# A change to a kernel

A Trainium2 kernel in raw Bass. Each change is traced through the code before it is run; then its result is given, and at the end why.

## The inputs

From the reference program:

~~~python
kernel_name = 'mk_xattn_ffn_d1_seqx_r2_6bf6b0'
~~~

The reference program's inputs, by name, type and shape:

~~~text
x: float32 [32, 512, 512]
ctx_1024: float32 [32, 512, 512]
L0_ffn_W_exp: float32 [512, 2048]
L0_ffn_b_exp: float32 [2048]
L0_ffn_up_weights: float32 [11, 1024, 2, 2]
L0_ffn_up_bias: float32 [2048]
L0_ffn_down_weights: float32 [11, 1024, 2, 2]
L0_ffn_W_con: float32 [2048, 512]
L0_ffn_b_con: float32 [512]
L0_ffn_down_bias: float32 [512]
~~~

## The kernel

This version passes the check below. Parts that the changes do not touch are left out, as marked.

~~~python
import concourse.bass as bass
from concourse import mybir
from contextlib import ExitStack
def xattn_ffn_program(nc, x_in, ctx_in, w_exp, b_exp, up_w, up_bias, down_w, w_con, b_con, down_bias, out):
    f32 = mybir.dt.float32
    f32r = mybir.dt.float32r
    i32 = mybir.dt.int32
    ALU = mybir.AluOpType
    ACT = mybir.ActivationFunctionType
    P = 128
    B, S, D = x_in.shape
    H = w_exp.shape[1]
    KD = D // P
    KH = H // P
# ... lines 15 to 21 left out
    J = 4
# ... lines 23 to 28 left out
    NM = 7
    RING = 8
    PER = NP * NM
    NX = 16
    MOVES = G * G
    XPOS = (0, 1, 4, 2, 5, 3, 6)
    XORDER = (0, 1, 3, 5, 2, 4, 6)
    W2_APART = 0
    W2_W1F = {1: 2, 2: 10, 3: 4, 4: 12, 6: 6, 7: 14}
    W2_DIRECT = {8: (0, 1), 9: (1, 0), 10: (1, 1), 11: (0, 0)}
    W2_NEXT_X = {13: 0, 14: 1, 5: 2, 12: 3}
# ... lines 40 to 46 stand in the diff
    NPRE = len(W1_ORDER)
    def token_rows(a):
        return a.rearrange("b s d -> (b s) d").rearrange("(g t j i) d -> g t i j d", g=G, t=T, j=J, i=Q)
    x_rows, ctx_rows, out_rows = token_rows(x_in), token_rows(ctx_in), token_rows(out)
    w1_dram = nc.dram_tensor("w1_products", (PER, P, 4 * P), f32, kind="Internal").ap()
    late_dram = nc.dram_tensor("w1_folded", (2, P, (NP - NPRE) * D), f32, kind="Internal").ap()
    up_dram = nc.dram_tensor("up_low_folded", (KH, P, D), f32, kind="Internal").ap()
    w2_dram = nc.dram_tensor("w2_split", (NP, P, 2, 2, D), f32, kind="Internal").ap()
    es = ExitStack()
    with es:
        def sb(name, shape, dt=f32, stack=es):
            return stack.enter_context(nc.sbuf_tensor(name, shape, dt))
        def sem(name):
            return es.enter_context(nc.semaphore(name))
        fold = ExitStack()
        wexp = sb("wexp", [P, KD, H], stack=fold)
        WT = sb("WT", [P, KH, D], stack=fold)
        wcon = sb("wcon", [P, KH, D], stack=fold)
        Z = sb("Z", [P, KH, D], stack=fold)
        HX = sb("HX", [P, 2, R, P], stack=fold)
        LX = sb("LX", [P, 2, KH, P], stack=fold)
        half = sb("half", [P, KH * P // 2], stack=fold)
        sel = sb("sel", [P, HIGH + 2, 2, P], stack=fold)
        fold.close()
        over = ExitStack()
        W1f = sb("W1f", [P, KH, KD, P], stack=over)
        w1_first = sb("w1_first", [P, 3, 2, 2 * P], f32r, stack=over)
        sb("gap_wt", [P, 20 * P], stack=over)
        csrc_a = sb("csrc_a", [P, 32 * P], f32r, stack=over)
        csrc_b = sb("csrc_b", [P, 32 * P], f32r, stack=over)
        sb("gap_wcon", [P, 80 * P], stack=over)
        parts_up = sb("parts_up", [P, 8 * P], f32r, stack=over)
        sb("gap_hx", [P, 60 * P], stack=over)
        sel_parts = sb("sel_parts", [P, 2, 2, P], f32r, stack=over)
        top_sel = sb("top_sel", [P, 4, 2, P], f32r, stack=over)
        stmp = sb("stmp", [P, 2, 4, 2 * P], stack=over)
        over.close()
        sums = ExitStack()
        sb("gap_next_x", [P, 304 * P], stack=sums)
        w2x = sb("w2x", [P, 4, 2, D], f32r, stack=sums)
        sums.close()
        folded = ExitStack()
        low_folded = sb("low_folded", [P, KH, D], stack=folded)
        folded.close()
        early = ExitStack()
        w2s = sb("w2s", [P, KH, D], f32r, stack=early)
        early.close()
        ghi = sb("ghi", [P, 2, 4, J * P], f32r)
        glo = sb("glo", [P, 2, 4, J * P], f32r)
        raw = sb("raw", [P, 2, KD, J * P])
        w1r = sb("w1r", [P, RING, 2, 2 * P], f32r)
        w2r = sb("w2r", [P, 2, 2, 2, D], f32r)
        g32 = sb("g32", [P, 4, J * P])
        st = sb("st", [P, 3, J * P])
# ... lines 101 to 109 stand in the diff
        kvT = sb("kvT", [P, D // Q, Q])
        decay = sb("decay", [P, D])
        bias_row = sb("bias_row", [P, D])
        ident = sb("ident", [P, P])
        scr = sb("scr", [P, 8 * P])
        carry = sb("carry", [P, D // Q])
# ... lines 116 to 159 left out
        ps = [es.enter_context(nc.psum_tensor(f"ps{i}", [P, 512], f32)) for i in range(8)]
        ps_a, ps_b, ps_c, ps_yb = ps[0:4]
        ps_ya = ps[4:8]
        end_bank = (ps_yb, ps_a, ps_c, ps_b)
        ps_f = ps[5:8]
# ... lines 165 to 186 left out
        coef_spread = sem("coef_spread")
# ... lines 188 to 190 left out
        yb_step = sem("yb_step")
        gelu_even_ready = sem("gelu_even_ready")
        bias_columns_ready = sem("bias_columns_ready")
        rank_matrix_ready = sem("rank_matrix_ready")
        gelu_ranked = sem("gelu_ranked")
        gelu_bias_ready = sem("gelu_bias_ready")
# ... lines 197 to 204 stand in the diff
        wsum_ready = sem("wsum_ready")
        top_spread = sem("top_spread")
        top_zeroed = sem("top_zeroed")
        top_sel_ready = sem("top_sel_ready")
        sel_padded = sem("sel_padded")
        lanes_ready = sem("lanes_ready")
# ... lines 211 to 246 left out
        xhi_ready = sem("xhi_ready")
        xlo_ready = sem("xlo_ready")
# ... lines 249 to 270 left out
        FOLD = [("WT", k, "dve" if k in (1, 3) else "act") for k in range(KH)]
        FOLD += [("low_up", k, "act") for k in range(KH)]
        FOLD += [("high_up", r, "act") for r in range(12)]
        FOLD += [("bcol", 0, "act")]
        FOLD += [("high_up", r, "act") for r in range(12, R)]
        FOLD += [("turn_high", q, "act") for q in range(R // 4)]
        FOLD += [("high_dn", r, "act") for r in range(4)]
        FOLD += [("bias_low", 0, "act")]
        FOLD += [("high_dn", r, "act") for r in range(4, 8)]
        FOLD += [("bias_turn", 0, "act")]
        FOLD += [("high_dn", r, "act") for r in range(8, R - 3)]
        FOLD += [("tokens", i, "act") for i in range(2)]
# ... lines 283 to 296 stand in the diff
            who, count = kept_count[fold_at(kind, i)]
# ... lines 298 to 303 stand in the diff
        LOW_PLACE = [(0, 448), (0, 384), (0, 256), (0, 0), (1, 0), (2, 0)]
        HIGH_PLACE = [(4, 448), (4, 384), (4, 256), (4, 0)]
        LOWS = LOW - 1
        WHOLE = range(2)
        PARTED = range(LOWS - 2, LOWS)
        PARTS = len(PARTED) + 1
# ... lines 310 to 324 left out
        UP_DONE = LOWS + HIGH
        ALL_DONE = 2 * UP_DONE
# ... lines 327 to 341 left out
        def kept(kind, i, bank):
            whole = bank[:, :]
# ... lines 344 to 351 left out
            if kind == "bias_low":
                return bias_by_block, bank[0:KH, 0:P]
# ... lines 354 to 363 left out
            if kind == "tokens":
                return raw[:, i // J, :, :].rearrange("p c (g j i) -> p c g j i", g=G, j=J)[:, :, :, i % J, :],\
                    whole.rearrange("p (c g i) -> p c g i", c=KD, g=G)
            assert kind == "back"
            return wcon[:, i, :], whole
        def w2_slot(i):
            slot = W2_USE[i][0]
            if slot in W2_W1F:
                return w2s[:, W2_W1F[slot]:W2_W1F[slot] + 2, :]
            if slot in W2_DIRECT:
                par, kk = W2_DIRECT[slot]
                return w2r[:, par, kk, :, :]
            if slot == W2_APART:
                return w2s[:, 1:NP + 2:NP, :]
            return w2x[:, W2_NEXT_X[slot], :, :]
# ... lines 379 to 413 left out
        def late_source(m):
            if m < 2:
                return late_top[:, 2 * m * P:2 * (m + 1) * P]
            return late_low[:, 2 * P:4 * P] if m == NM - 1 else late_sum[:, m - 2, :]
        def late_number(p, m):
            return (p - NPRE) * NM + m + 1
        def late_in_slot(slot, before=PER):
            return len([n for n in range(NPRE * NM, before) if n % RING == slot])
# ... lines 422 to 462 left out
        def _(sp):
# ... lines 464 to 476 left out
            for k in range(KH):
                who, count = kept_count[fold_at("low_up", k)]
                sp.wait_ge(fold_kept[who], count)
# ... lines 480 to 488 left out
            sp.wait_ge(coef_spread, spread_count(1, LOWS - 1))
# ... lines 490 to 501 left out
            def store_w1(n):
                p = W1_ORDER[n]
                for g, (m0, m1) in enumerate(GROUPS):
                    sp.wait_ge(w1_lo, NG * n + g + 1)
                    sp.dma_start(w1_dram[p * NM + m0:p * NM + m1].rearrange("m p n -> p m n"),
                                 w1_stage(n, g).rearrange("p m a n -> p m (a n)").bitcast(f32))\
                      .then_inc(w1_store_of(n, g)[0], NX)
            def store_w2(i):
                k = W2_ORDER[i]
                who, count = kept_count[fold_at("low_dn", i)]
                sp.wait_ge(fold_kept[who], count)
                to, src = w2_dram[k % NP, :, k // NP], w2_slot(i)
                if W2_USE[i][0] != W2_APART:
                    to, src = to.rearrange("p a d -> p (a d)"), src.rearrange("p a d -> p (a d)")
                sp.dma_start(to, src.bitcast(f32)).then_inc(w2_stored[W2_USE[i][0]], NX)
# ... lines 517 to 524 left out
            sp.wait_ge(w1_stored[0][0], NX)
            load_w1(RING - 1, RING - 1)
            store_w1(3)
            for i in range(5):
                store_w2(i)
            def load_late(p):
# ... lines 531 to 538 stand in the diff
                sp.dma_start(late_top[:, :], late_dram[0][:, cols]).then_inc(late_loaded, NX)
                sp.dma_start(late_low[:, :], late_dram[1][:, cols]).then_inc(late_loaded, NX)
            def store_late(p, ms):
                for m in ms:
                    n = p * NM + m
                    sp.wait_ge(late_lo_ready, late_number(p, m))
                    sp.dma_start(w1_dram[n], w1r[:, n % RING, :, :].rearrange("p a n -> p (a n)").bitcast(f32))\
                      .then_inc(late_kept[n % RING], NX)
            def refill(u, p, m, last):
                n = p * NM + m + RING
                if last and n >= PER:
                    return
                if u == 0 and NPRE * NM <= n < PER:
# ... lines 552 to 554 left out
                sp.wait_ge(m_done, u * PER + (p * NM + m + 1))
# ... lines 556 to 569 left out
            def body(u, par, first, last):
# ... lines 571 to 574 left out
                for p in range(NP):
# ... lines 576 to 578 left out
                    for m in range(NM):
# ... lines 580 to 583 left out
                        if first and p >= NPRE and m == 2:
                            store_late(p, range(4, NM))
# ... lines 586 to 590 left out
                        if first and p == 0 and m in (2, 3, 4):
                            store_w2(3 + m)
                        if first and p == 0 and m == 4:
                            sp.wait_ge(fold_made, fold_at("tokens", 2 * J - 1) + 1)
                            load_tokens(kv, 0, ctx_rows, u * 2 + 2, ctx_loaded[0])
                        if first and p == 0 and m == NM - 1:
# ... lines 597 to 604 stand in the diff
                            sp.wait_ge(xlo_ready, (u + 1) * NM)
                            load_tokens(raw[:, 1, :, :], 0, ctx_rows, u * 2 + 3, ctx_loaded[1])
                        if p == 1 and m == 2 and not first:
                            store(u - 1, 1 - par)
                        if go and p == 1 and m == 5:
                            if first:
# ... lines 611 to 613 left out
                        if go and p == 4 and m < G:
                            if m == 0:
                                sp.wait_ge(xlo_ready, (u + 1) * NM)
# ... lines 617 to 632 left out
        def _(pool):
            nc.gpsimd.memset(ident[:, :], 0.0).then_inc(ident_zero, 1)
            pool.wait_ge(ident_zero, 1)
            nc.gpsimd.affine_select(out=ident[:, :], in_=ident[:, :], compare_op=ALU.not_equal, fill=1.0, base=0,
# ... lines 637 to 674 left out
            pool.wait_ge(fold_made, fold_at("low_up", KH - 1) + 1)
            nc.gpsimd.memset(top_parts[1].bitcast(f32), 0.0).then_inc(top_zeroed, 1)
            def high_matrix(dn):
                pool.wait_ge(path_product, ALL_DONE if dn else UP_DONE)
                pool.wait_ge(mask_ready, 1)
                if dn:
                    pool.wait_ge(coef_spread, ALL_DONE)
# ... lines 682 to 770 left out
            pool.wait_ge(m_done, NM - 2)
            pool.wait_ge(bias_row_ready, 1)
            add_bias(1, 1, xs[0])
            pool.wait_ge(m_done, NM)
# ... lines 775 to 787 left out
            def late_lo(p, ms):
                for m in ms:
                    slot = (p * NM + m) % RING
# ... lines 791 to 794 left out
            def body_first(x):
# ... lines 796 to 815 left out
                late_lo(NPRE + 3, range(NM))
# ... lines 817 to 828 left out
                pool.dma_start(out_rows[g, end * 2], xs[end % 2][Q * g:Q * g + Q, 0:J, :]).then_inc(last_stored, NX)
        @block.scalar
        def _(act):
            load_coefs(act, up_w, 0)
            load_top(act, up_w, 0)
            act.dma_start(bias_rows[0:KH, :], b_exp.rearrange("(k p) -> k p", p=P)).then_inc(bias_loaded, NX)
# ... lines 835 to 849 stand in the diff
            def square(u, h):
                act.wait_ge(ctx_loaded[h], (u + 1) * (G * NX))
                act.activation(ctx_rows_of(h), ctx_rows_of(h), ACT.Square).then_inc(squared, 1)
            def coefs_hi(dn, stage):
                act.wait_ge(low_loaded[dn], LOW_LOADS * NX)
                act.wait_ge(parts_zeroed[dn], 1)
                act.activation(low_part(dn, stage, 0), low_whole(dn, stage), ACT.Copy).then_inc(coef_hi, 1)
            def normalise(j):
                act.wait_ge(shift_step, 3)
                act.wait_ge(x1_ready, J)
                act.activation(kv[:, j, :], xs[0][:, j, :], ACT.Identity, bias=shift[:, 0, j:j + 1],
                               scale=rstd2[:, j:j + 1]).then_inc(xn_ready, 1)
            def weights_hi(n, groups=range(NG)):
# ... lines 863 to 866 left out
                for g in groups:
                    if g == 2:
                        act.wait_ge(wsum_ready, 4 * n + 4)
                    stored, count = w1_store_of(n, g)
                    wait(act, stored, count * NX)
                    act.activation(w1_stage(n, g)[:, :, 0, :], w1_group(n, g), ACT.Copy).then_inc(w1_hi, 1)
            def tokens_hi(u, m, first):
                if not first:
                    act.wait_ge(m_done, u * PER + (m + 1 - NM))
                if m in (0, 1):
                    if first:
                        wait_kept(act, "tokens", J - 1)
                    else:
                        act.wait_ge(xT_moved[0], moved_by(u))
                elif m == 5:
                    if first:
                        wait_kept(act, "tokens", 2 * J - 1)
                    else:
                        act.wait_ge(xT_moved[1], moved_by(u))
                else:
                    act.wait_ge(xsum_ready, u * 4 + {3: 1, 4: 2, 2: 3, 6: 4}[m])
                act.activation(xop[:, XPOS[m], 0, :, :], x_source(m), ACT.Copy).then_inc(xhi_ready, 1)
            def top_hi(dn):
                act.wait_ge(top_loaded[dn], NX)
                act.wait_ge(top_zeroed, dn + 1)
                act.activation(top_part(dn, 0), top_whole(dn), ACT.Copy).then_inc(coef_hi, 1)
            act.wait_ge(ident_ready, 1)
            act.activation(scr[:, 1016:1024], ident[:, 0:8], ACT.Gelu)
# ... lines 895 to 913 left out
            for e in range(E):
                last = act.activation(HX[:, 0, :, :].rearrange("p r (k e) -> p r k e", e=E)[:, :, :, e],
                                      high_full.rearrange("p (r k) -> p r k", r=R), ACT.Copy, scale=same_e[:, e:e + 1])
            last.then_inc(high_matrix_ready, 1)
            for r in range(R):
# ... lines 919 to 926 stand in the diff
                    normalise((r - 9) // 2)
            for q in range(R // 4):
                fold_step("turn_high", q)
            weights_hi(0)
            for r in range(3):
                fold_step("high_dn", r)
            act.wait_ge(high_matrix_ready, 2)
            act.activation(rank_matrix.rearrange("p (r e) -> p r e", e=E), rank_major(ident[:, :]), ACT.Copy)\
# ... lines 935 to 947 left out
            for i in range(2):
                fold_step("tokens", i)
            for r in range(13, R):
                fold_step("high_dn", r)
            for i in range(2, J):
                fold_step("tokens", i)
            weights_hi(3)
            for q in range(KH // 4):
                fold_step("turn_low", q)
            for k in range(4):
                fold_step("back", k)
            for k in range(4, 10):
# ... lines 960 to 985 stand in the diff
                    act.activation(st[:, i, :], bank[:, :], ACT.Copy).then_inc(copied, 1)
                def gelu_summed(p, q, k):
                    act.wait_ge(h_ready, u * (NP * 3) + (p * 3 + q + 1))
                    act.activation(g32[:, q, :], g32[:, q, :], ACT.Gelu, bias=gelu_bias[:, k:k + 1])\
                       .then_inc(gelu_ready, 1)
                def gelu_direct(p, q, k):
                    act.wait_ge(m_done, u * PER + (p * NM + NM))
# ... lines 993 to 996 left out
                def round_g(p, q, n):
# ... lines 998 to 1000 left out
                    act.activation(ghi[:, p % 2, q, :], g32[:, q, :], ACT.Copy).then_inc(ghi_ready, 1)
                def late_hi(p, ms):
                    for m in ms:
                        n = p * NM + m
# ... lines 1005 to 1008 left out
                        if 2 <= m < NM - 1:
                            act.wait_ge(late_summed, 4 * (p - NPRE) + (2, 2, 3, 4)[m - 2])
                        act.activation(w1r[:, slot, 0, :], late_source(m), ACT.Copy).then_inc(late_hi_ready, 1)
                for p in range(NP):
# ... lines 1013 to 1016 left out
                    if first and p == 0:
                        tokens_hi(u, 4, True)
                    if first and p == 2:
                        square(u + 1, 1)
                    if ahead:
                        tokens_hi(u + 1, 0, False)
                    if behind:
                        tokens_hi(u, 2, False)
                        tokens_hi(u, 4, False)
                    copy(p, 1, ps_b, 2)
                    if behind:
                        tokens_hi(u, 6, False)
                    if first and p == 0:
                        for k in (W2_BEHIND, W2_BEHIND + 1):
                            fold_step("low_dn", k)
                        copy(p, 2, ps_c, 3)
                        act.wait_ge(w1_stored[0][0], NPRE // 2 * NX)
                        act.wait_ge(w1_stored[0][1], NPRE // 2 * NX)
                        tokens_hi(u, 6, True)
                        for slot in (W2_APART, 1, 2):
                            act.wait_ge(w2_stored[slot], NX)
                        act.wait_ge(gelu_ranked, 1)
                        act.activation(gelu_bias[:, :], ps_yb[:, 0:KH], ACT.Copy).then_inc(gelu_bias_ready, 1)
                        act.wait_ge(gelu_bias_ready, 1)
                    if first and p == 1:
                        act.wait_ge(w2_stored[3], 2 * NX)
                        for slot in (4, 6, 7):
                            act.wait_ge(w2_stored[slot], NX)
                    gelu_summed(p, 0, p)
                    round_g(p, 0, 1)
                    if first and p == 0:
                        for k in range(W2_BEHIND + 2, KH):
                            fold_step("low_dn", k)
                    if first and p == 1:
                        square(u + 1, 0)
                    if ahead:
                        tokens_hi(u + 1, 1, False)
                    if not (first and p == 0):
                        copy(p, 2, ps_c, 3)
                    if later:
                        late_hi(p + 1, (0, 1))
# ... lines 1058 to 1065 left out
                    if ahead:
                        tokens_hi(u + 1, 3, False)
# ... lines 1068 to 1079 left out
                    if ahead:
                        tokens_hi(u + 1, 5, False)
# ... lines 1082 to 1085 left out
        def _(dve):
# ... lines 1087 to 1097 left out
            nc.vector.reduce_sum(same_e, ident[:, :].rearrange("p (k e) -> p e k", e=E), axis=mybir.AxisListType.X)\
# ... lines 1099 to 1106 left out
            def path_products(dn, first, stages, places, full, spare, outer):
                prev = None
                for stage in range(stages):
                    n = outer << (stage + 1)
                    cur = (full if (stages - 1 - stage) % 2 == 0 else spare)[:, 0:n]
                    bank, col = places[stage]
                    dve.wait_ge(coef_spread, spread_count(dn, first + max(stage, PARTED[0] - 1)))
                    if prev is None:
                        last = nc.vector.tensor_copy(cur.rearrange("p (o a l) -> p o a l", o=outer, a=2),
                                                     spread_view(ps[bank][:, col:col + n], first, stage, outer))
                    else:
# ... lines 1118 to 1120 left out
                        for c in range(banks):
                            coef = spread_view(ps[bank + c][:, col:col + m], first, stage, outer // banks)
# ... lines 1123 to 1149 left out
            def top_products(dn):
                dve.wait_ge(path_product, spreads(dn, LOWS - 1))
                for c, bank in enumerate(TOP_PLACE[dn]):
                    dve.wait_ge(top_spread, dn * TOPS + c + 1)
                    whole, paths = LX[:, dn, 4 * c:4 * c + 4, :], half[:, 2 * c * P:2 * (c + 1) * P]
                    coef = spread_view(ps[bank][:, :], 0, LOW - 1, KH // 4)
# ... lines 1156 to 1161 left out
                    else:
                        last = path_stage(nc.vector, flat(whole), paths, coef, LOW - 1)
                last.then_inc(low_matrix_ready, 1)
            def high_products(dn):
                if dn:
                    dve.wait_ge(high_matrix_ready, 1)
# ... lines 1168 to 1177 stand in the diff
                elif FOLD[n][2] == "dve":
                    dve.wait_ge(fold_made, n + 1)
                    nc.vector.tensor_copy(*kept(kind, i, bank)).then_inc(fold_kept["dve"], 1)
            def weights_lo(n):
                for g, (m0, m1) in enumerate(GROUPS):
                    dve.wait_ge(w1_hi, NG * n + g + 1)
# ... lines 1184 to 1242 left out
            def normalise(u, h, x, j):
# ... lines 1244 to 1248 left out
                if u == 0:
# ... lines 1250 to 1253 left out
                    if h:
                        dve.wait_ge(fold_made, fold_at("tokens", j) + 1)
# ... lines 1256 to 1269 left out
            def tokens_lo(u, m):
                dve.wait_ge(xhi_ready, u * NM + (XPOS[m] + 1))
                nc.vector.tensor_tensor(out=xop[:, XPOS[m], 1, :, :], in0=x_source(m),
                                        in1=xop[:, XPOS[m], 0, :, :].bitcast(f32), op=ALU.subtract).then_inc(xlo_ready, 1)
            def token_sum(u, i, first=False):
                r11, r12 = raw[:, 0, 0:2, :], raw[:, 1, 0:2, :]
                r21, r22 = raw[:, 0, 2:4, :], raw[:, 1, 2:4, :]
                if i == 0:
                    if first:
                        wait_kept(dve, "tokens", 2 * J - 1)
                    else:
                        dve.wait_ge(xT_moved[1], moved_by(u))
                    dve.wait_ge(xlo_ready, u * NM + 1)
                if i in (1, 2, 3):
                    dve.wait_ge(xsum_ready, u * 4 + i)
                if i == 2:
                    dve.wait_ge(xlo_ready, u * NM + (XPOS[3] + 1))
                out, a, b = ((r11, r12, r11), (r12, r22, r12), (r11, r22, r11), (r21, r21, r11))[i]
                nc.vector.tensor_tensor(out=out, in0=a, in1=b, op=ALU.subtract).then_inc(xsum_ready, 1)
# ... lines 1289 to 1324 left out
            scan_chunk(1, 1, 3)
            gate(1, 1, xs[0], 0)
            weights_lo(2)
            gate(1, 1, xs[0], 1)
            gate(1, 1, xs[0], 2)
            gate(1, 1, xs[0], 3)
# ... lines 1331 to 1355 stand in the diff
                if u == 0:
                    dve.wait_ge(bias_added, 2 * J)
                nc.vector.tensor_tensor(out=x[:, j, :], in0=ps_ya[j][:, :], in1=x[:, j, :], op=ALU.add)\
                    .then_inc(ya_out, 1)
            def add_b(u, p, x, j):
                dve.wait_ge(d_done, u * (NP * 2 * J) + (p * 2 * J + 2 * j + 2))
# ... lines 1362 to 1367 left out
            def body(u, par, first, last):
# ... lines 1369 to 1374 left out
                def block_sum(p, n, bank, i, m):
                    q = (0, 1, 2)[n]
                    dve.wait_ge(m_done, u * PER + (p * NM + m + 1))
# ... lines 1378 to 1380 left out
                    nc.vector.tensor_tensor(out=by_chunk(g32[:, q, :]), in0=by_token(bank[:, :]),
# ... lines 1382 to 1387 left out
                for p in range(NP):
# ... lines 1389 to 1394 left out
                    if old:
                        tokens_lo(u, 5)
                        tokens_lo(u, 2)
                        token_sum(u, 3)
# ... lines 1399 to 1407 left out
                    if go and p == 5:
                        scan_chunk(tb, 1, 3)
                    if go and p == 6:
                        gate(tb, 1, nxt, 3)
                    block_sum(p, 0, ps_a, 0, 1)
                    take_b(p - 1, 0)
                    if old:
                        tokens_lo(u, 4)
                    if first and p == 0:
                        for k in (W2_BEHIND, W2_BEHIND + 1):
                            fold_step("low_dn", k)
                        tokens_lo(u, 6)
                    if go and p == 1 and not first:
                        scan_chunk(ta, 0, 1)
                    if go and p == 2 and first:
                        scan_chunk(ta, 0, 3)
                    if go and p == 2 and not first:
                        stats1(u + 1, 0, nxt, range(J))
# ... lines 1426 to 1432 left out
                        normalise(u + 1, 1, nxt, 0)
                        normalise(u + 1, 1, nxt, 1)
                    if go and p == 7:
                        tokens_lo(u + 1, 0)
                    low_part(p, 0)
                    take_b(p - 1, 1)
                    block_sum(p, 1, ps_b, 2, 4)
                    if first and p == 0:
                        for k in range(W2_BEHIND + 2, KH):
                            fold_step("low_dn", k)
                    if old:
                        tokens_lo(u, 6)
                        finish_a(u - 1, nxt, 0)
                        finish_a(u - 1, nxt, 1)
                    if go and p == 1:
                        scan_chunk(ta, 0, 0 if first else 2)
                    if go and p == 2 and first:
# ... lines 1450 to 1462 left out
                    if go and p == 7:
                        token_sum(u + 1, 0)
                        tokens_lo(u + 1, 1)
                        token_sum(u + 1, 1)
# ... lines 1467 to 1485 left out
                    if go and p == 7:
                        tokens_lo(u + 1, 3)
                        token_sum(u + 1, 2)
# ... lines 1489 to 1495 left out
            def finish_end(j):
                dve.wait_ge(d_done, end * (NP * 2 * J) + ((NP - 1) * 2 * J + (3 if j < 2 else 4)))
                nc.vector.tensor_tensor(out=x_end[:, j, :], in0=ps_ya[j][:, :], in1=x_end[:, j, :], op=ALU.add)\
# ... lines 1499 to 1512 left out
        def _(pe):
            pe.wait_ge(ident_ready, 1)
            def spread(dn):
                def stage_spread(src, place, stage, choice, order):
                    rows, off, n = src_place(stage)
                    bank, col = place
                    v = src[0:rows, off:off + n].rearrange(order, o=KH, a=2, b=2)
                    for bit in range(2):
                        last = nc.tensor.matmul(ps[bank][:, col:col + n // 2], sel[0:rows, choice, bit, :],
                                                v[:, :, :, :, bit], start=(bit == 0), stop=(bit == 1))
                    last.then_inc(coef_spread, 1)
                def whole_spread(place, stage):
                    bank, col = place
                    n = 2 << stage
                    for i in range(n):
                        at = col + i * KH
                        last = nc.tensor.matmul(ps[bank][:, at:at + KH], low_lanes[dn][:, n - 2 + i, :], ident[0:KH, 0:KH],
                                                start=True, stop=True)
                    last.then_inc(coef_spread, 1)
                def parted_spread(place, stage):
                    rows, off, n = src_place(stage)
                    bank = place[0]
                    for c in range(n // 1024):
                        for bit in range(2):
                            at = off + bit * (n // 2) + c * 512
                            last = nc.tensor.matmul(ps[bank + c][:, :], sel_parts[:, stage - PARTED[0], bit, :],
                                                    low_parts[dn][:, at:at + 512],
                                                    start=(bit == 0), stop=(bit == 1))
                    last.then_inc(coef_spread, 1)
# ... lines 1542 to 1571 left out
                    pe.wait_ge(high_loaded[dn], HIGH_LOADS * NX)
                    pe.wait_ge(sel_ready, 2 * (len(PARTED) + len(PLAIN) + HIGH))
                    if dn:
                        pe.wait_ge(path_product, UP_DONE)
                    for b in stages:
                        stage_spread(high_src[dn], HIGH_PLACE[b], b, b, "q (l o a b) -> q o a l b")
# ... lines 1578 to 1586 stand in the diff
                        .then_inc(fold_made, 1)
                    return
                if kind == "bcol":
                    pe.wait_ge(bias_loaded, 4 * NX)
                    nc.tensor.transpose(bank[:, 0:2 * KH], bias_rows, ident[0:2 * KH, 0:2 * KH]).then_inc(fold_made, 1)
                    return
                if kind == "bias_low":
                    pe.wait_ge(bias_columns_ready, 2)
                    for k in range(KH):
                        last = nc.tensor.matmul(bank[0:KH, 0:P], bias_column[k // 8][:, k % 8, :], LX[:, 0, k, :],
                                                start=(k == 0), stop=(k == KH - 1))
                    last.then_inc(fold_made, 1)
                    return
                if kind == "bias_turn":
                    wait_kept(pe, "bias_low", 0)
                    nc.tensor.transpose(bank[:, 0:KH], bias_by_block, ident[0:KH, 0:KH]).then_inc(fold_made, 1)
                    return
                if kind == "low_dn":
                    k = W2_ORDER[i]
# ... lines 1606 to 1616 stand in the diff
                for c in range(4):
                    o = bank[:, c * P:(c + 1) * P]
                    block_c = slice(c * P, (c + 1) * P)
                    if kind == "WT":
                        last = nc.tensor.transpose(o, wexp[:, c, i * P:(i + 1) * P], ident[:, :])
                    elif kind == "high_up":
                        last = nc.tensor.matmul(o, Z[:, i, block_c], HX[:, 0, i, :], start=True, stop=True)
                    elif kind == "turn_high":
                        last = nc.tensor.transpose(o, HX[:, 1, 4 * i + c, :], ident[:, :])
                    elif kind == "high_dn":
                        last = nc.tensor.matmul(o, wcon[:, i, block_c], HX[:, 1, i, :], start=True, stop=True)
                    elif kind == "turn_low":
                        last = nc.tensor.transpose(o, LX[:, 1, 4 * i + c, :], ident[:, :])
                    elif kind == "tokens":
                        last = nc.tensor.transpose(o, kv[:, i % J, block_c], ident[:, :])
                    elif kind == "back":
                        last = nc.tensor.transpose(o, Zd[:, c, i * P:(i + 1) * P], ident[:, :])
                last.then_inc(fold_made, 1)
# ... lines 1635 to 1668 left out
            for r in range(R):
# ... lines 1670 to 1677 left out
                if r == R - 4:
                    for i in range(2):
                        fold_step("tokens", i)
            for i in range(2, J):
                fold_step("tokens", i)
# ... lines 1683 to 1687 left out
            for k in range(KH):
                if k == 10:
                    for i in range(J, J + 2):
                        fold_step("tokens", i)
                fold_step("back", k)
            for i in range(J + 2, 2 * J):
                fold_step("tokens", i)
            wait_kept(pe, "turn_low", KH // 4 - 1)
            def product(u, p, m, first):
                n = p * NM + m
                slot = n % RING
                if p == 0:
                    pe.wait_ge(xlo_ready, u * NM + (XPOS[m] + 1))
                if first and p >= NPRE:
                    pe.wait_ge(late_lo_ready, late_number(p, m))
                elif first and n < NM:
                    pe.wait_ge(w1_lo, NG * (NPRE - 1) + [m0 <= m < m1 for m0, m1 in GROUPS].index(True) + 1)
                else:
                    skipped = 0 if first else late_in_slot(slot)
                    pe.wait_ge(w1_loaded[slot], (u * (PER // RING) + n // RING + (slot == RING - 1) - skipped) * NX)
                if m == 0 and not (first and p == 0):
                    pe.wait_ge(gelu_ready, u * (NP * 4) + (p * 4 - 1))
                if m == 2:
                    pe.wait_ge(copied, u * (NP * 3) + (p * 3 + 1))
                if m == 3 and not (first and p == 0):
                    pe.wait_ge(h_ready, u * (NP * 3) + p * 3)
                if m == 4:
                    pe.wait_ge(copied, u * (NP * 3) + (p * 3 + 2))
                if m == 5:
                    pe.wait_ge(copied, u * (NP * 3) + (p * 3 + 3))
                if m == 6:
                    pe.wait_ge(h_ready, u * (NP * 3) + (p * 3 + 2))
                bank = (ps_b, ps_a, ps_b, ps_c, ps_b, ps_c, ps_b)[m]
                opens = m in (0, 1, 3)
                terms = [(w, v, c) for c in range(2) for w, v in ((0, 0), (0, 1), (1, 0))]
                for i, (w, v, c) in enumerate(terms):
                    last = nc.tensor.matmul(bank[:, :], w1r[:, slot, w, c * P:(c + 1) * P], xop[:, XPOS[m], v, c, :],
                                            start=(opens and i == 0), stop=(i == len(terms) - 1), skip_group_check=True)
                last.then_inc(m_done, 1)
            terms_of = ((ghi, 0), (ghi, 1), (glo, 0))
            def down_a(u, p, part, first):
                kk, js = part // 2, (0, 1) if part % 2 == 0 else (2, 3)
                q = (0, 3)[kk]
                if first and p == 0 and part == 0:
                    wait_kept(pe, "low_dn", KH - 2)
                    wait_kept(pe, "low_dn", KH - 1)
# ... lines 1734 to 1740 left out
                for j in js:
                    for i, (g, w) in enumerate(terms_of):
                        last = nc.tensor.matmul(ps_ya[j][:, :], g[:, p % 2, q, j * P:(j + 1) * P], w2r[:, p % 2, kk, w, :],
                                                start=(p == 0 and kk == 0 and i == 0),
                                                stop=(p == NP - 1 and kk == 1 and i == 2), skip_group_check=True)
# ... lines 1746 to 1757 left out
            def body(u, par, first, last):
                def before(p, part, j):
                    if p:
                        if part is not None:
                            down_a(u, p - 1, part, first)
                        else:
                            down_b(u, p - 1, j, first)
                    elif not first:
                        if part is not None:
                            down_a(u - 1, NP - 1, part, False)
# ... lines 1768 to 1787 stand in the diff
                for p in range(int(first), NP):
                    product(u, p, 0, first)
                    before(p, 0, None)
                    product(u, p, 1, first)
                    before(p, None, 0)
                    product(u, p, 2, first)
                    before(p, 1, None)
                    product(u, p, 3, first)
                    before(p, None, 1)
                    product(u, p, 4, first)
                    before(p, 2, None)
                    product(u, p, 5, first)
                    before(p, None, 2)
                    product(u, p, 6, first)
# ... lines 1802 to 1839 left out
~~~

## The check

Each version is built for the chip and then run in the instruction-level simulator with its race detector on. The run must end, and the outputs must be finite and agree with the reference within bounds. A version can fail by a data race, a semaphore race, a deadlock, NaN or inf, wrong values, a read of memory that it has not written, or a refusal by the build. The simulator fills memory that was never written with NaN and refuses most reads of bytes that still belong to an earlier tile.

## Change 1, to the kernel above

~~~diff
--- before.py
+++ after.py
@@ -40,7 +40,7 @@
     W2_SLOTS = 15
     W2_ORDER = (2, 3, 4, 5, 6, 7, 12, 13, 8, 1, 9, 0, 14, 15, 10, 11)
     W2_USE = [(i, 0) for i in range(14)] + [(3, 1), (14, 0)]
-    W2_BEHIND = 12
+    W2_BEHIND = 10
     GROUPS = ((0, 2), (6, 7), (2, 6))
     NG = len(GROUPS)
     W1_ORDER = (1, 2, 3, 0)
@@ -101,9 +101,6 @@
         late_top = sb("late_top", [P, D])
         xop = sb("xop", [P, NM, 2, 2, J * P], f32r)
         xs1 = sb("x1", [P, 2 * J, D])
-        minus = ExitStack()
-        neg_ident = sb("neg_ident", [P, P], f32r, stack=minus)
-        minus.close()
         late_low = sb("late_low", [P, D])
         xs = [sb("x0", [P, 2 * J, D]), xs1]
         kv = sb("kv", [P, J, D])
@@ -197,8 +194,6 @@
         fold_made = sem("fold_made")
         fold_kept = {"act": sem("fold_kept_act"), "dve": sem("fold_kept_dve")}
         hi_split = sem("hi_split")
-        neg_ident_ready = sem("neg_ident_ready")
-        hi_taken = sem("hi_taken")
         bias_row_ready = sem("bias_row_ready")
         high_loaded = [sem("high_up_loaded"), sem("high_dn_loaded")]
         HIGH_LOADS = KH - 1
@@ -283,14 +278,14 @@
         FOLD += [("high_dn", r, "act") for r in range(R - 3, R)]
         FOLD += [("tokens", i, "act") for i in range(2, J)]
         FOLD += [("turn_low", q, "act") for q in range(KH // 4)]
+        BACK = len(FOLD)
         FOLD += [("back", k, "act") for k in range(10)]
         FOLD += [("tokens", i, "act") for i in range(J, J + 2)]
-        FOLD += [("back", k, "act") for k in range(10, KH)]
+        FOLD += [("back", k, "act" if k in (12, 15) else "dve") for k in range(10, KH)]
         FOLD += [("tokens", i, "act") for i in range(J + 2, 2 * J)]
-        FOLD += [("low_dn", k, "split" if k % 2 else "act") for k in range(KH)]
+        FOLD += [("low_dn", k, "dve") for k in range(KH)]
         kept_count, kept_so_far = [], {"act": 0, "dve": 0}
         for _, _, who in FOLD:
-            who = "dve" if who == "split" else who
             kept_so_far[who] += 1
             kept_count.append((who, kept_so_far[who]))
         def wait_kept(eng, kind, i):
@@ -298,6 +293,12 @@
             eng.wait_ge(fold_kept[who], count)
         def fold_at(kind, i):
             return [(a, b) for a, b, _ in FOLD].index((kind, i))
+        def fold_bank(n):
+            if n < BACK:
+                return ps_f[n % 3]
+            return (ps_ya[0], *(ps_f[(BACK + i) % 3] for i in range(3)))[(n - BACK) % 4]
+        def fold_before(n):
+            return n - 3 if n < BACK else n - 4
         def src_place(stage):
             n = 4 * KH << stage
             return (P // 2) >> stage, n - 4 * KH, n
@@ -531,8 +532,6 @@
                 if p == NPRE:
                     sp.wait_ge(late_stored, 2 * NX)
                     sp.wait_ge(gelu_bias_ready, 1)
-                    wait_kept(sp, "low_dn", KH - 2)
-                    wait_kept(sp, "low_dn", KH - 1)
                 else:
                     sp.wait_ge(late_lo_ready, late_number(p, 0) - 1)
                 cols = slice((p - NPRE) * D, (p - NPRE + 1) * D)
@@ -597,8 +596,8 @@
                             sp.wait_ge(w1_stored[1][1], NPRE // 2 * NX)
                         refill(u, p, m, last)
                         if first and p == 0 and m >= NM - 2:
-                            store_w2(W2_BEHIND + 2 * (m - NM + 2))
-                            store_w2(W2_BEHIND + 2 * (m - NM + 2) + 1)
+                            store_w2(KH - 4 + 2 * (m - NM + 2))
+                            store_w2(KH - 4 + 2 * (m - NM + 2) + 1)
                         if first and p == 1 and m < 4:
                             store_w2(8 + m)
                         if go and p == int(first) and m == (2 if first else NM - 1):
@@ -835,15 +834,11 @@
             act.dma_start(bias_rows[KH:2 * KH, :], up_bias.rearrange("(k p) -> k p", p=P)).then_inc(bias_loaded, NX)
             def fold_step(kind, i):
                 n = fold_at(kind, i)
-                bank = ps_f[n % 3]
+                bank = fold_bank(n)
                 if kind == "low_dn":
                     act.wait_ge(fold_made, n + 1)
                     w2_space_free(act, i)
                     act.activation(w2_slot(i)[:, 0, :], bank[:, :], ACT.Copy).then_inc(hi_split, 1)
-                    if i % 2:
-                        act.wait_ge(hi_taken, i // 2 + 1)
-                        act.activation(w2_slot(i - 1)[:, 1, :], ps_f[(n - 1) % 3][:, :], ACT.Copy)\
-                           .then_inc(fold_kept["act"], 1)
                 elif FOLD[n][2] == "act":
                     act.wait_ge(fold_made, n + 1)
                     act.activation(*kept(kind, i, bank), ACT.Copy).then_inc(fold_kept["act"], 1)
@@ -919,8 +914,6 @@
                 fold_step("high_up", r)
                 if r == 6:
                     square(0, 1)
-                    act.wait_ge(coef_spread, ALL_DONE)
-                    act.activation(neg_ident[:, :], ident[:, :], ACT.Copy, scale=-1.0).then_inc(neg_ident_ready, 1)
                 if r == 11:
                     fold_step("bcol", 0)
                 if r in (9, 11, 13, 15):
@@ -960,26 +953,24 @@
                 fold_step("back", k)
             for i in range(J, J + 2):
                 fold_step("tokens", i)
-            for k in range(10, KH):
-                fold_step("back", k)
+            fold_step("back", 12)
+            tokens_hi(0, 0, True)
+            fold_step("back", 15)
+            tokens_hi(0, 1, True)
             for i in range(J + 2, 2 * J):
                 fold_step("tokens", i)
-            tokens_hi(0, 0, True)
             for k in range(2):
                 fold_step("low_dn", k)
-            tokens_hi(0, 1, True)
+            tokens_hi(0, 3, True)
             for k in range(2, 4):
                 fold_step("low_dn", k)
-            for k in range(4, 6):
-                fold_step("low_dn", k)
-            tokens_hi(0, 3, True)
-            for k in range(6, 8):
-                fold_step("low_dn", k)
             tokens_hi(0, 5, True)
-            for k in range(8, W2_BEHIND):
+            for k in range(4, 7):
                 fold_step("low_dn", k)
             act.wait_ge(w1_stored[0][2], NPRE // 2 * NX)
             tokens_hi(0, 2, True)
+            for k in range(7, W2_BEHIND):
+                fold_step("low_dn", k)
             def body(u, par, first, last):
                 def copy(p, i, bank, m):
                     act.wait_ge(m_done, u * PER + (p * NM + m + 1))
@@ -1168,10 +1159,8 @@
                 path_products(dn, LOWS, HIGH, HIGH_PLACE, high_full, high_half, R)
             def fold_step(kind, i):
                 n = fold_at(kind, i)
-                bank = ps_f[n % 3]
+                bank = fold_bank(n)
                 if kind == "low_dn":
-                    if i % 2 == 0:
-                        return
                     dve.wait_ge(hi_split, i + 1)
                     nc.vector.tensor_tensor(out=w2_slot(i)[:, 1, :], in0=bank[:, :], in1=w2_slot(i)[:, 0, :].bitcast(f32),
                                             op=ALU.subtract).then_inc(fold_kept["dve"], 1)
@@ -1331,25 +1320,27 @@
             weights_lo(3)
             for j in range(J):
                 normalise(0, 1, xs[0], j)
+            for k in (10, 11, 13, 14):
+                fold_step("back", k)
             tokens_lo(0, 0)
+            tokens_lo(0, 1)
+            token_sum(0, 0, first=True)
             for k in range(2):
                 fold_step("low_dn", k)
-            tokens_lo(0, 1)
+            token_sum(0, 1)
             for k in range(2, 4):
                 fold_step("low_dn", k)
-            token_sum(0, 0, first=True)
+            tokens_lo(0, 3)
+            token_sum(0, 2)
             for k in range(4, 6):
                 fold_step("low_dn", k)
-            token_sum(0, 1)
-            tokens_lo(0, 3)
+            tokens_lo(0, 5)
             for k in range(6, 8):
-                fold_step("low_dn", k)
-            tokens_lo(0, 5)
-            token_sum(0, 2)
-            for k in range(8, W2_BEHIND):
                 fold_step("low_dn", k)
             tokens_lo(0, 2)
             token_sum(0, 3)
+            for k in range(8, W2_BEHIND):
+                fold_step("low_dn", k)
             tokens_lo(0, 4)
             def finish_a(u, x, j):
                 dve.wait_ge(d_done, u * (NP * 2 * J) + ((NP - 1) * 2 * J + (5 if j < 2 else 7)))
@@ -1578,9 +1569,9 @@
                 return low, high, top
             def fold_step(kind, i):
                 n = fold_at(kind, i)
-                bank = ps_f[n % 3]
-                if n >= 3:
-                    who, count = kept_count[n - 3]
+                bank = fold_bank(n)
+                if n >= 3 and n != BACK:
+                    who, count = kept_count[fold_before(n)]
                     pe.wait_ge(fold_kept[who], count)
                 if kind == "low_up":
                     nc.tensor.matmul(bank[:, :], LX[:, 0, i, :], WT[:, i, :], start=True, stop=True)\
@@ -1606,11 +1597,6 @@
                     wait_kept(pe, "back", k)
                     nc.tensor.matmul(bank[:, :], LX[:, 1, k, :], wcon[:, k, :], start=True, stop=True)\
                         .then_inc(fold_made, 1)
-                    if i % 2:
-                        pe.wait_ge(neg_ident_ready, 1)
-                        pe.wait_ge(hi_split, i)
-                        nc.tensor.matmul(ps_f[(n - 1) % 3][:, :], neg_ident[:, :], w2_slot(i - 1)[:, 0, :],
-                                         start=False, stop=True, skip_group_check=True).then_inc(hi_taken, 1)
                     return
                 if kind == "tokens":
                     pe.wait_ge(xn_ready, i + 1)
@@ -1768,20 +1754,25 @@
                         else:
                             down_b(u - 1, NP - 1, j, False)
                 if first:
-                    for k in range(W2_BEHIND - 2):
+                    for k in range(4):
                         fold_step("low_dn", k)
                     product(u, 0, 0, first)
-                    for k in (W2_BEHIND - 2, W2_BEHIND - 1):
+                    for k in range(4, 6):
                         fold_step("low_dn", k)
-                    for m in (1, 2, 3):
-                        product(u, 0, m, first)
+                    product(u, 0, 1, first)
+                    for k in range(6, W2_BEHIND):
+                        fold_step("low_dn", k)
+                    product(u, 0, 2, first)
+                    for k in (W2_BEHIND, W2_BEHIND + 1):
+                        fold_step("low_dn", k)
+                    product(u, 0, 3, first)
                     pe.wait_ge(rank_matrix_ready, 1)
                     pe.wait_ge(gelu_even_ready, 1)
                     nc.tensor.matmul(ps_yb[:, 0:KH], rank_matrix, gelu_even, start=True, stop=True).then_inc(gelu_ranked, 1)
-                    for k in (W2_BEHIND, W2_BEHIND + 1):
+                    for k in range(W2_BEHIND + 2, W2_BEHIND + 4):
                         fold_step("low_dn", k)
                     product(u, 0, 4, first)
-                    for k in range(W2_BEHIND + 2, KH):
+                    for k in range(W2_BEHIND + 4, KH):
                         fold_step("low_dn", k)
                     for m in (5, 6):
                         product(u, 0, m, first)
~~~

### Trace

1. The hunks in order.
- W2_BEHIND goes from 12 to 10.
- neg_ident goes, with neg_ident_ready and hi_taken.
- FOLD: back 10, 11, 13, 14 are kept by "dve", back 12 and 15 by "act"; every low_dn is kept by "dve". BACK, fold_bank and fold_before are new and rotate four banks from BACK on.
- load_late loses two fold_kept waits.
- store_w2 in p 0 names KH - 4 and up.
- ACT fold_step uses fold_bank and loses the correction copy. Its fold order and the places of tokens_hi(0, 0), (0, 1), (0, 3), (0, 5), (0, 2) change.
- DVE fold_step handles even i. The DVE preamble gains four back steps and reorders tokens_lo and token_sum.
- PE fold_step waits on fold_before, except at n = BACK, and loses the neg_ident matmul. Its low_dn steps are spread between products.

2. Banks. ps_f = ps[5:8] and ps_ya[0] = ps[4]. n = BACK takes ps[4]. BACK+1 takes ps_f[BACK%3] and waits for BACK-3, which had the same bank. BACK+2 and BACK+3 match BACK-2 and BACK-1. BACK+4 takes ps[4] again and waits for BACK. From there each step waits for the previous holder. The rotation closes.

3. Does the unwaited n = BACK meet an old reader of ps[4]? The printed user is HIGH_PLACE (4, ...), read by DVE path_products. HX[:, 1] is built from those products, and turn_high and high_dn on PE consume HX[:, 1] before BACK. That chain orders the printed reads. TOP_PLACE is in unprinted lines; turn_low consumes LX[:, 1], which follows top_products. No conflict shows.

4. Keep counts. WT 1 and 3 give dve 1 and 2; back 10, 11, 13, 14 give 3 to 6; low_dn 0 to 15 give 7 to 22. DVE code runs back (10, 11, 13, 14), then low_dn 0..9 before the body, 10 and 11, then 12..15: the same order. ACT runs tokens 4, 5, back 12, back 15, tokens 6, 7, as in FOLD. The counts agree.

5. Is a low_dn pair complete when dve counts it? DVE waits `hi_split, i + 1`, which ACT raises after reading the bank and writing the high half. The subtract reads the bank after that, and its increment covers both halves. store_w2 and the PE bank reuse therefore need only that count. down_a waits for low_dn 14 and 15, count 22, so ps[4] to ps[7] are free.

6. Cycles. Offsets from BACK: back 0..9 at 0..9, tokens 4, 5 at 10, 11, back 10..15 at 12..17, tokens 6, 7 at 18, 19, low_dn 0 at 20.
- back 14 (16) waits for back 10, back 15 (17) for back 11, tokens 6 for back 12, tokens 7 for back 13, low_dn 0 for back 14. None needs a later DVE step.
- token_sum(0, 0) waits for ACT's tokens 7, which needs only those.
- low_dn 8 and 9 precede product 2. ACT reaches 7..9 after tokens_hi(0, 2).
- low_dn 10 and 11 precede product 3. ACT takes them after copy(0, 1), which needs m_done 3. Products 0..2 are already issued.
- low_dn 12 and 13 wait for 8 and 9; 14 and 15 wait for 10 and 11, which DVE takes after block_sum(0, 0), m_done 2. DVE takes 12..15 after m_done 5, which PE reaches first. No cycle shows.

7. xhi_ready order: XPOS gives m = 0, 1, 3, 5, 2, 4, 6 the counts 1 to 7, and ACT emits exactly that order. token_sum 0 waits for xlo 1, and token_sum 2 waits for xlo 3, issued just before it. These hold.

8. SBUF overlap, in units of P fp32. Fold: wexp 0-64, WT 64-128, wcon 128-192, Z 192-256, HX 256-288, LX 288-320. Later: ghi 0-32, glo 32-64, raw 64-96, w1r 96-128, w2r 128-160, g32 160-176, st 176-188, late_top 188-192, xop 192-304. xop position 0 is 192-208: the high half is 192-200 and the low half 200-208. It lies on Z.

9. Who still reads Z when xop is first written? back i transposes `Zd[:, c, i * P:(i + 1) * P]`. Zd's definition is in left-out lines. The index has KD blocks of H columns, 64 P in all. W1f occupies 0-64 and wcon is the destination of back, so Zd as Z in c-major order is what the printed uses suggest. Then back i reads 192+i, 208+i, 224+i and 240+i.

10. tokens_hi(0, 0) on ACT follows back 12, so back 0..12 have completed. It writes 192-200, read by back 0..7. Ordered. tokens_hi(0, 1) writes 208-216 after back 15, also ordered.

11. tokens_lo(0, 0) on DVE writes 200-208, whose last block, 207, back 15 reads at c = 0. DVE's waits beforehand: fold_made for back 14, then `xhi_ready, 1`, raised by ACT after back 12 and before ACT's own wait for back 15. PE's back 15 needs only back 11's keep, so it can be running. Nothing orders its end before the DVE write. The old order had tokens_hi(0, 0) after tokens 7 on ACT, which covered back 15 through xhi_ready. That cover is gone. tokens_lo(0, 1) needs xhi_ready 2, after back 15, so only the first is exposed.

12. Could another DVE wait supply the order? normalise waits on tokens 0..3, earlier than BACK; weights_lo(3) waits on w1_hi, also earlier in ACT order. token_sum(0, 0), with its tokens 7 wait, comes after the two tokens_lo. None does.

13. load_late: late_top, 188-192, is wcon[:, 15], read by low_dn i = 13. gelu_bias_ready follows only low_dn 11. If the call stands after store_w2(15) on SP, that store's wait covers it. The call site is left out, so this stays open.

14. w2_slot reuse: slots 8, 9, 10 land on wcon 2..7, consumed at i = 0..5, and slot 11 on wcon 0, 1, consumed by i = 11. Slots 13 and 14 lie on LX[:, 1], 304-320, and are written at i = 13 and 15 after their k are used. These placements are unchanged.

15. Weighing. Counts, banks and cycles hold. The unordered pair is PE's back 15 read of Z against DVE's tokens_lo(0, 0) write of xop position 0, low half, resting on Zd being Z in c-major order. load_late is a weaker second. The forecast is a data race at tokens_lo(0, 0); if the layout of Zd is otherwise, the version probably passes.

Verdict before the run: it fails with a data race (chance of passing: 30 in 100).

### Result

The version failed with a data race.

~~~text
RaceCondition: Single-core race (core 0)
WRITE(xop) without proper synchronization with prior op READ(Z) which is PE instruction #407, but this WRITE is only synchronized with PE instructions through #406.
Prior Instruction I-17254 :  PE Matmult wait:S[fold_kept_dve]>=4 out=[dt.float32@ps6_set:[[512, 128], [1, 128]]] in=[dt.float32@ident_set:[[128, 128], [1, 128]], dt.float32@Z_set+1920:[[8192, 128], [1, 128]]] start_tensor_calc=True stop_tensor_calc=True is_transpose=True tile_size=(128, 128) tile_position=(0, 0) 
Current Instruction I-8683 : DVE TensorTensor wait:S[xhi_ready]>=1 out=[dt.float32r@xop_set+1024:[[14336, 128], [1, 1024]]] in=[dt.float32@raw_set:[[4096, 128], [1, 1024]], dt.float32@xop_set:[[14336, 128], [1, 1024]]] op=AluOpType.subtract  update:S[xlo_ready]++1
~~~

## Trying a fix

Step 11: PE #407 is `back` 15 reading Z+1920; DVE's write at xop+1024 follows only #406, so it needs #407's `fold_made`. Same slip: `copy(p, 2, ps_c, 3)` writes `st[:, 2]`, 184-188, `wcon[:, 14]`, which `low_dn` 12 reads; ACT's earlier steps now stop at 11.

~~~diff
--- before.py
+++ after.py
@@ -1021,4 +1021,5 @@
                         for k in (W2_BEHIND, W2_BEHIND + 1):
                             fold_step("low_dn", k)
+                        act.wait_ge(fold_made, fold_at("low_dn", W2_BEHIND + 2) + 1)
                         copy(p, 2, ps_c, 3)
                         act.wait_ge(w1_stored[0][0], NPRE // 2 * NX)
@@ -1323,4 +1324,5 @@
             for k in (10, 11, 13, 14):
                 fold_step("back", k)
+            dve.wait_ge(fold_made, fold_at("back", 15) + 1)
             tokens_lo(0, 0)
             tokens_lo(0, 1)
~~~

Each wait names the PE read that must end before the overlay is written. No cycle arises: `back` 15 needs `back` 11, already kept, and `low_dn` 12 needs `low_dn` 8 and products 0 to 3, none of which needs `copy(0, 2)`. No semaphore count changes. The remaining risk is `late_top` on `wcon[:, 15]`: its load likely follows `store_w2(15)`, but the call is left out. A pass is likely. Chance of passing: 82 in 100.

The patched version passed the check.

The run confirms that the two waits together suffice in the simulator; the patched version was not run on a chip. It tested neither wait alone, so the one before `copy(p, 2, ps_c, 3)` rests on the printed lines. The patch cures. It gives up the overlap of `tokens_lo(0, 0)` with `back` 15 and of that copy with `low_dn` 12. Taking `back` 15 before `tokens_hi(0, 0, True)` would also mend the first pair. The `late_top` remark guesses at a left-out call.

## Why change 1 failed

The deciding rule is from the code and message: no wait chain joins the read to the write. A signal covers only what its engine had itself finished or had waited for when raising it. Before the change, tokens 7 stood ahead of `tokens_hi(0, 0, True)` on ACT.

For the second pair the same rule holds on one engine: `m_done` from product 3 says nothing of a PE step issued later. Formerly ACT took `low_dn` 12 and 13 before `copy(0, 2)`; `W2_BEHIND = 10` moved them behind it. No message named this pair, and the body of `w2_space_free`, which ACT calls in `low_dn` 10 and 11 before that copy, is left out, so only the printed lines speak for it.

The Trainium skill's overview calls unsynced concurrent access to the same memory a real hazard. A chip could transpose overwritten weights (not run).

The trace in hindsight. The forecast was right and by the true cause; step 11 decided it. Step 9 rested on the left-out definition of Zd, and the message settles it: the operand is Z at 15 × 128. Step 3 leaned partly on unprinted users of ps[4].

Step 8 lists st at 176-188, but no later step sets it against the wcon blocks that low_dn still reads, so the weighing in step 15 names one unordered pair where the printed lines show two. Its last clause, a probable pass if Zd were laid out otherwise, does not follow, because the pair on `st` does not depend on Zd.

Step 13 left load_late open. The patched version passed with the two `wait_kept(sp, "low_dn", ...)` lines still removed, so the check needs neither. What orders the load stays unprinted.

To carry over. When a change moves a step earlier or later on one engine, list which last readers of the aliased bytes its signal or its place in the order used to cover. Check each part of every buffer laid over them against the readers that are now left out.
